# A change to a kernel

A Trainium2 kernel in raw Bass. Each change is traced through the code before it is run; then its result is given, and at the end why.

## The inputs

From the reference program:

~~~python
kernel_name = 'mk_cond_resid_d2_seqx_r4_dc1de0'
~~~

The reference program's inputs, by name, type and shape:

~~~text
x: float32 [16, 256, 256]
cond_64: float32 [16, 64]
mask_BxS_bf1: bool [16, 256]
L0_cond_g_norm: float32 [256]
L0_cond_Wq: float32 [256, 1024]
L0_cond_Wkv: float32 [256, 128]
L0_cond_q_scale: float32 [64]
L0_cond_k_scale: float32 [64]
L0_cond_null_attn_bias: float32 [16]
L0_cond_w0: float32 [1, 256]
L0_cond_b0: float32 [256]
L0_cond_g0: float32 [256]
L0_cond_w1: float32 [256, 256]
L0_cond_b1: float32 [256]
L0_cond_g1: float32 [256]
L0_cond_w2: float32 [256, 16]
L0_cond_b2: float32 [16]
L0_cond_Wout: float32 [1024, 256]
L0_cond_g_out: float32 [256]
L1_cond_wt: float32 [8, 256]
L1_cond_wg: float32 [8, 64]
L1_cond_w_gate: float32 [8, 256, 128]
L1_cond_w_up: float32 [8, 256, 128]
L1_cond_w_down: float32 [8, 128, 256]
L1_cond_sw_gate: float32 [256, 256]
L1_cond_sw_up: float32 [256, 256]
L1_cond_sw_down: float32 [256, 256]
~~~

## The kernel

This version passes the check below. Parts that the changes do not touch are left out, as marked.

~~~python
from contextlib import ExitStack
import numpy as np
import concourse.bass as bass
from concourse import mybir
ALU = mybir.AluOpType
ACT = mybir.ActivationFunctionType
AX = mybir.AxisListType.X
F32 = mybir.dt.float32
BF16 = mybir.dt.bfloat16
F32R = mybir.dt.float32r
U8 = mybir.dt.uint8
U32 = mybir.dt.uint32
I32 = mybir.dt.int32
P = 128
B, N, D = 16, 256, 256
HEADS, DH = 16, 64
PAIRS = HEADS // 2
KC = D // P
E, SHARED = 8, 2
BLOCKS = E + SHARED
COND = 64
NULL_ROWS = 64
TOK = 512
TILES = TOK // P
BB = TOK // N
ROUNDS = B * N // TOK
GROUPS = 4
STEPS = 4
ALL = GROUPS * STEPS
GH = 2 * STEPS
KVN = 2 * DH + HEADS
LN_EPS = 1e-5
# ... lines 33 to 41 stand in the diff
    te.matmul(dst, a_lo, b_hi, start=False, stop=False)
    return te.matmul(dst, a_hi, b_lo, start=False, stop=stop)
class Events:
    def __init__(self, sem, per, base=0):
        self.sem, self.per, self.base = sem, per, base
    def at(self, r, c):
        return r * self.per + (c + self.base)
def need(eng, ev, r, c):
    value = ev.at(r, c)
    if isinstance(value, int) and value <= ev.base:
        return
    eng.wait_ge(ev.sem, value)
def stand(eng, waited):
    eng.sem_inc(waited, 1)
class Chain:
    def __init__(self, ev):
        self.ev, self.r, self.c = ev, 0, 0
    def start(self, r):
        self.r, self.c = r, 0
    def link(self, eng, ins):
        self.c += 1
        assert self.c <= self.ev.per
        ins.then_inc(self.ev.sem, 1)
# ... lines 65 to 73 stand in the diff
    out_t = out.rearrange("(r t p) d -> r p t d", t=TILES, p=P)
    with ExitStack() as ctx:
        def sb(name, shape, dt=F32):
            return ctx.enter_context(nc.sbuf_tensor(name, shape, dt))
        def ps(name, shape):
            return ctx.enter_context(nc.psum_tensor(name, shape, F32))
        def events(name, per, base=0):
# ... lines 81 to 88 stand in the diff
        null_bias = sb("null_bias", [P, HEADS])
        Unull = sb("Unull", [P, D])
# ... lines 91 to 93 left out
        ident = sb("ident", [P, P])
# ... lines 95 to 99 left out
        xnT = [sb(f"xnT_{part}", [P, KC, TOK], F32R) for part in ("hi", "lo")]
# ... lines 101 to 105 left out
        T_SIZE = 2 * GH * (N + 1 + P + 1)
        work = sb("work", [P, T_SIZE])
# ... lines 108 to 114 stand in the diff
              for i in range(2)]
        T0 = [work[:, 2 * GH * (N + 1) + i * GH * (P + 1):2 * GH * (N + 1) + (i + 1) * GH * (P + 1)]
# ... lines 117 to 131 left out
        kss = sb("kss", [P, TILES])
        rk = sb("rk", [P, TILES])
# ... lines 134 to 144 stand in the diff
        lgx = sb("lgx", [P, TILES])
        lgc = sb("lgc", [P, TILES, E])
# ... lines 147 to 153 left out
        oh1 = sb("oh1", [P, TILES, E])
        oh2 = sb("oh2", [P, TILES, E])
# ... lines 156 to 173 stand in the diff
        pst = misc[:, 8:20].rearrange("p (t s) -> p t s", t=2)
        pmv = misc[:, 20:24].rearrange("p (t s) -> p t s", t=2)
# ... lines 176 to 190 left out
        Wq_in = qs[:, 0:KC, :]
        wprod = qs[:, KC:2 * KC, :].rearrange("p c (h d) -> p (c h) d", h=HEADS)
        Wkvn_in = work[:, 4096:4096 + KC * KVN].rearrange("p (c k) -> p c k", c=KC)
        psS = ps("psS", [P, 2, 512])
# ... lines 195 to 202 stand in the diff
        pre_v = events("pre_v", 0)
        pre_p = events("pre_p", 0)
# ... lines 205 to 216 stand in the diff
        mk_done = events("mk_done", 1)
        kss_done = events("kss_done", 1)
# ... lines 219 to 227 left out
        pn_done = events("pn_done", GROUPS)
# ... lines 229 to 235 stand in the diff
        ysum = events("ysum", TILES, 1)
        vchain = {n: Chain(events("v_" + n, k)) for n, k in
# ... lines 238 to 241 left out
        sq_done = events("sq_done", TILES)
# ... lines 243 to 246 left out
        x1T_a = events("x1T_a", 1)
        lex_done = events("lex_done", 1)
        wT_done = events("wT_done", 1)
# ... lines 250 to 255 left out
        hw_done = events("hw_done", E, 1)
# ... lines 257 to 267 left out
        x1T_ps = events("x1T_ps", 2)
# ... lines 269 to 275 stand in the diff
        PRE_SMALL = 16 * 12
# ... lines 277 to 280 left out
        def _(sp):
            sp.sem_inc(wscr_in.sem, wscr_in.base)
            sp.sem_inc(out_in.sem, out_in.base)
            sp.dma_start(rows_b, rows[0:5, :].rearrange("n d -> (n d)").rearrange("(a m) -> a m", a=1)
                         .to_broadcast([P, 5 * D])).then_inc(ld_small.sem, 16)
            sp.dma_start(gout[:], rows[5:6, :].to_broadcast([P, D])).then_inc(ld_small.sem, 16)
            sp.dma_start(smalls_b[:, 0:224], smalls.to_broadcast([P, 224])).then_inc(ld_small.sem, 16)
            sp.dma_start(w1s, w1).then_inc(ld_small.sem, 16)
            sp.dma_start(w2s, w2).then_inc(ld_small.sem, 16)
            sp.dma_start(vnull[0:DH, :], condR[1:2, :].rearrange("a d -> d a")).then_inc(ld_small.sem, 16)
            sp.dma_start(vnull[DH:P, :], condR[1:2, :].rearrange("a d -> d a")).then_inc(ld_small.sem, 16)
            sp.dma_start(gn, gnorm).then_inc(ld_small.sem, 16)
            sp.dma_start(condTs, condT).then_inc(ld_small.sem, 16)
            sp.dma_start(wgTs, wgT).then_inc(ld_small.sem, 16)
            sp.dma_start(Wt[:], wt).then_inc(ld_small.sem, 16)
            sp.dma_start(Wkvn_in[:, :, 0:2 * DH], wkv).then_inc(ld_small.sem, 16)
            def load_norm_x(r):
                need(sp, xn_done, r - 1, TILES)
                stand(sp, waited_sp)
                sp.dma_start(xin[:], x_t[r]).then_inc(xin_in.sem, 16)
            def load_round(r):
                need(sp, mk_done, r - 1, 1)
                stand(sp, waited_sp)
                sp.dma_start(mask8[:], mask[:, bass.ds(r * TOK, TOK)]).then_inc(mask_in.sem, 16)
# ... lines 305 to 311 stand in the diff
                stand(sp, waited_sp)
                sp.dma_start(wscr.ap(), WT[:]).then_inc(wscr_in.sem, 16)
                sp.wait_ge(wscr_in.sem, wscr_in.at(m, 16))
                for e in range(E):
                    if e >= WB_RING:
                        need(sp, hw_done, m, e - WB_RING + 1)
# ... lines 318 to 330 stand in the diff
            sp.wait_ge(pre_d.sem, 16)
            sp.dma_start(bscr2.ap().rearrange("p h j -> h p j"),
                         bass.AP(tensor=bscr, offset=P - 1, ap=[[2 * N, HEADS], [-1, P], [1, N]])) \
# ... lines 334 to 348 stand in the diff
        @block.gpsimd
        def _(pool):
            pool.sem_inc(hw_done.sem, hw_done.base)
            pool.memset(ident[:], 0.0).then_inc(pre_p.sem, 1)
            pool.memset(neghalf[:], -0.5).then_inc(pre_p.sem, 1)
            pool.iota(posi[:], pattern=[[-P, 2]], base=N - 1, channel_multiplier=-1).then_inc(pre_p.sem, 1)
            pool.iota(iota8i[:], pattern=[[1, E]], base=0, channel_multiplier=0).then_inc(pre_p.sem, 1)
# ... lines 356 to 360 left out
            pool.tensor_tensor(nrs, nss, neghalf[:, 0:1], ALU.pow).then_inc(pre_p.sem, 1)
# ... lines 362 to 367 stand in the diff
            def attention(r, moe, following):
                need(pool, kss_done, r, 1)
                pool.tensor_tensor(rk[:], kss[:], neghalf[:, 0:TILES], ALU.pow).then_inc(rk_done.sem, 1)
# ... lines 371 to 391 stand in the diff
                    norm_x(following)
            def weigh(m, k):
# ... lines 394 to 400 stand in the diff
            with pool.Fori(1, ROUNDS - 1) as r:
# ... lines 402 to 406 left out
        def _(act):
            for k, v in enumerate((V_SILU0, V_SILU1)):
                act.wait_ge(pre_v.sem, v)
                act.activation(pe, ph, ACT.Exp, scale=-1.0).then_inc(pre_a.sem, 1)
            def attention(r, moe):
                need(act, xnT_ps, r, 1)
                act.activation(xnT[0][:, 0, :], psT[:, 0, :], ACT.Copy).then_inc(xnT_a.sem, 1)
# ... lines 414 to 422 left out
                for t in range(TILES):
                    if t == 1:
                        need(act, kdT_ps, r, 1)
                        act.activation(KB[0:DH, :, 0, :], psO[0:DH, :].rearrange("p (b j) -> p b j", b=BB),
# ... lines 427 to 441 stand in the diff
                    need(act, qT_ps, r, 2 * t + 1)
# ... lines 443 to 455 stand in the diff
                sl = g % 2
# ... lines 457 to 466 left out
            def turned(r, n):
                need(act, pt1_ps, r, n + 1)
                need(act, pv_ps, r, n - 1)
                act.activation(PT[n % 2][:, :, P:3 * P], psT[:, 0, :].rearrange("p (h c) -> p h c", h=2),
# ... lines 471 to 484 stand in the diff
                act.activation(leaky[k % 2][:], psG[:], ACT.Relu, scale=(1 - LEAKY) / LEAKY) \
                    .then_inc(relu_done.sem, 1)
# ... lines 487 to 495 left out
        def _(dve):
            for ev in (leaky_done, h_done, ysum):
                dve.sem_inc(ev.sem, ev.base)
            count = [0]
            def pre(ins):
                count[0] += 1
                ins.then_inc(pre_v.sem, 1)
                dve.wait_ge(pre_v.sem, count[0])
                return count[0]
# ... lines 505 to 564 left out
            n = pre(dve.tensor_copy(relbuf[:, 0:N], psO[0:HEADS, 0:N]))
# ... lines 566 to 572 stand in the diff
                                      None, ALU.mult))
            pre(dve.tensor_tensor(wprod, Wq_in.rearrange("p c (h d) -> p (c h) d", h=HEADS),
                                  knull.unsqueeze(1).to_broadcast([P, KC * HEADS, DH]), ALU.mult))
            pre(dve.tensor_reduce(wnull, wprod, AX, ALU.add))
            pre(dve.tensor_copy(Wkvn_in[:, :, 2 * DH:], wnull.rearrange("p (c h) -> p c h", c=KC)))
            for src, cols in ((Wkvn_in, slice(0, KVN)), (Wq_in, slice(KVN, KVN + HEADS * DH))):
# ... lines 579 to 585 stand in the diff
                ch = vchain["ln1"]
# ... lines 587 to 591 left out
                stand(dve, waited)
# ... lines 593 to 596 left out
                dve.tensor_scalar(ve[:], mv[:, :, 1], LN_EPS, None, ALU.add).then_inc(ln_var.sem, 1)
            def norm_x(r):
                need(dve, rstd_done, r, 1)
                for t in range(TILES):
                    dve.tensor_scalar(xn[:, t, :], xin[:, t, :], mv[:, t, 0:1], rstd[:, t:t + 1],
                                      ALU.subtract, ALU.mult).then_inc(xn_done.sem, 1)
            def attention(r, moe, following):
                need(dve, xnT_ps, r, 2)
                dve.tensor_copy(xnT[0][:, 1, :], psT[:, 1, :]).then_inc(xnT_v.sem, 1)
                for c, ev in ((0, xnT_a), (1, xnT_v)):
                    need(dve, ev, r, 1)
                    dve.tensor_tensor(xnT[1][:, c, :], psT[:, c, :], xnT[0][:, c, :].bitcast(F32),
                                      ALU.subtract).then_inc(xnT_v.sem, 1)
# ... lines 610 to 617 stand in the diff
                ch.link(dve, dve.tensor_tensor(ksq[:], kvs[:, :, 0:DH], kvs[:, :, 0:DH], ALU.mult))
                ch.link(dve, dve.tensor_reduce(kss[:], ksq[:], AX, ALU.add))
# ... lines 620 to 624 left out
                for i in range(2):
                    ins = dve.tensor_tensor(kd[:, :, i, :], kn[:], qk_scale[:].unsqueeze(1)
# ... lines 627 to 630 left out
                for t in range(TILES):
                    if t == 1:
# ... lines 633 to 640 stand in the diff
                    if t >= 1:
# ... lines 642 to 646 left out
                ch.link(dve, dve.tensor_tensor(null_s[:], null_s[:], null_bias[:].unsqueeze(1)
# ... lines 648 to 668 stand in the diff
                        turned(r, n - LAG)
# ... lines 670 to 679 left out
                stand(dve, waited)
# ... lines 681 to 684 left out
                dve.tensor_scalar(ve2[:], mv2[:, :, 1], LN_EPS, None, ALU.add).then_inc(y_var.sem, 1)
# ... lines 686 to 722 left out
            def scores(r, g, s):
# ... lines 724 to 734 left out
                stand(dve, waited)
# ... lines 736 to 755 left out
            def router(m):
                ch = vchain["router"]
                ch.start(m)
# ... lines 759 to 765 stand in the diff
                dve.tensor_tensor(lgc[:], lg[:], lgx[:].unsqueeze(2).to_broadcast([P, TILES, E]),
                                  ALU.subtract).then_inc(lg_done.sem, 1)
# ... lines 768 to 772 left out
                stand(dve, waited)
# ... lines 774 to 776 left out
                stand(dve, waited)
# ... lines 778 to 790 left out
                ch.link(dve, dve.tensor_tensor(wsel[:], oh1[:], score[:], ALU.mult))
# ... lines 792 to 808 stand in the diff
            with dve.Fori(1, ROUNDS - 1) as r:
# ... lines 810 to 825 stand in the diff
                .then_inc(pre_t.sem, 1)
            for layer in range(2):
                te.wait_ge(pre_v.sem, (V_ACT0, V_ACT1)[layer])
                for t in range(2):
                    for c in range(KC):
                        mm = te.transpose(psS[:, layer, c * N + t * P:c * N + (t + 1) * P],
                                          ph[:, t, c * P:(c + 1) * P], ident[:])
                mm.then_inc(pre_t.sem, 1)
                te.wait_ge(pre_v.sem, (V_HT0, V_HT1)[layer])
                w, n = ((w1s, D), (w2s, HEADS))[layer]
                for t in range(2):
                    for c in range(KC):
                        mm = te.matmul(psT[:, layer, t * n:(t + 1) * n], phT[:, c, t * P:(t + 1) * P],
                                       w[:, c, :], start=(c == 0), stop=(c == KC - 1))
                mm.then_inc(pre_t.sem, 1)
            te.wait_ge(pre_v.sem, V_REL)
# ... lines 842 to 850 stand in the diff
            def attention(r, moe):
                need(te, xn_done, r, TILES)
                for c in range(KC):
                    for t in range(TILES):
                        mm = te.transpose(psT[:, c, t * P:(t + 1) * P], xn[:, t, c * P:(c + 1) * P], ident[:])
                    mm.then_inc(xnT_ps.sem, 1)
# ... lines 857 to 860 left out
                for t in range(TILES):
                    for c in range(KC):
                        mm = products(te, psT[:, t // 2, (t % 2) * 2 * P:(t % 2 + 1) * 2 * P],
                                      [part[:, c, t * P:(t + 1) * P] for part in xnT],
                                      [part[:, c, 0:2 * P] for part in Wqkv], c == 0, c == KC - 1)
                    if t % 2 == 1:
                        mm.then_inc(kv_ps.sem, 1)
# ... lines 868 to 870 left out
                for t in range(TILES):
                    if t == 1:
                        need(te, kvs_done, r, 2)
                        need(te, kd_done, r, 1)
                        for tt in range(TILES):
                            mm = te.transpose(psO[:, tt * P:(tt + 1) * P],
                                              kd[:, tt, :, :].rearrange("p a d -> p (a d)"), ident[:])
# ... lines 878 to 896 stand in the diff
                    need(te, qn_done, r, t + 1)
                    if n >= 4:
                        need(te, qT_a if half == 0 else qT_v, r, t - 1)
                    for q in range(4):
# ... lines 901 to 908 stand in the diff
                need(te, kb_v, r, 1)
                need(te, mk_done, r, 1)
# ... lines 911 to 918 stand in the diff
                        value(r, n - LAG - 1)
# ... lines 920 to 923 left out
                for t in range(TILES):
                    dst = psS[:, t // 2, (t % 2) * D:(t % 2 + 1) * D]
                    for p in range(PAIRS):
# ... lines 927 to 934 stand in the diff
                q0 = bb * N
# ... lines 936 to 944 left out
            def turn(r, n):
# ... lines 946 to 949 left out
                for i in range(2):
                    for j in range(2):
                        mm = te.transpose(psT[:, 0, (2 * i + j) * P:(2 * i + j + 1) * P],
                                          T1[sl][:, 2 * s + i, j * P:(j + 1) * P], ident[:])
                mm.then_inc(pt1_ps.sem, 1)
# ... lines 955 to 957 left out
                for i in range(2):
                    mm = te.transpose(psT[:, 1, i * P:(i + 1) * P], T0[sl][:, 2 * s + i, 0:P], ident[:])
                if s == STEPS - 1:
                    te.transpose(psT[0:GH, 1, 2 * P:3 * P], T0[sl][:, :, P], ident[:])
                    mm = te.transpose(psT[0:GH, 1, 3 * P:4 * P], T1[sl][:, :, N], ident[:])
                mm.then_inc(pt0_ps.sem, 1)
            def value(r, n):
# ... lines 965 to 971 left out
                for i in range(2):
                    mm = te.matmul(psO[i * DH:(i + 1) * DH, P:N], kvs[:, 2 * bb + 1, DH:2 * DH],
                                   PT[n % 2][:, i, N:N + P], start=False, stop=True)
                mm.then_inc(pv_ps.sem, 1)
# ... lines 976 to 1020 stand in the diff
            m = ROUNDS - 1
            turn_x1(m)
# ... lines 1023 to 1030 stand in the diff
    a = {k: np.asarray(v) for k, v in a.items()}
    def chunks(w):
# ... lines 1033 to 1039 stand in the diff
        "condT": cond.T,
        "condR": cond,
        "mask": a["mask_BxS_bf1"].reshape(1, B * N).view(np.uint8),
# ... lines 1043 to 1050 stand in the diff
        "gnorm": a["L0_cond_g_norm"].reshape(KC, P).T,
        "rows": np.stack([a["L0_cond_w0"][0], a["L0_cond_b0"], a["L0_cond_g0"], a["L0_cond_b1"],
# ... lines 1053 to 1068 left out
~~~

## The check

Each version is built for the chip and then run in the instruction-level simulator with its race detector on. The run must end, and the outputs must be finite and agree with the reference within bounds. A version can fail by a data race, a semaphore race, a deadlock, NaN or inf, wrong values, a read of memory that it has not written, or a refusal by the build. The simulator fills memory that was never written with NaN and refuses most reads of bytes that still belong to an earlier tile. The race detector takes semaphore waits and drains, with what follows from them, as order. Queue order serves between TensorE's matmuls and transposes, except in the row-tile case below; on another engine it does not order a compute instruction's write after an earlier compute instruction's read, whatever the distance. It also counts as data races, when nothing orders them, two engines on one PSUM bank and 32-partition quadrant, reads included; two matmuls from different row tiles of one tiling mode into one bank and quadrant; and two Pool instructions in which different Q7 cores both read or both write the same 16 partitions, the cores being counted from each operand's start partition. A wait on an engine's compute instruction covers its earlier compute instructions. Most reads of SBUF or PSUM bytes last written under another tensor's name are refused, padding included.

## Change 1, to the kernel above

~~~diff
--- before.py
+++ after.py
@@ -33,9 +33,13 @@
 BIG = 1e30
 LEAKY = 0.01
 ORDER = list(range(E, BLOCKS)) + list(range(E))
-WB_RING = 4
+WB_RING = 2
+H_RING = 3
+W_RING = 3
 LAG = 4
-AT_STEP = {0: 6, 2: 7, 16: 8, 18: 9}
+GATE_AT = {0: 5, 3: 6, 6: 7, 9: 8, 12: 9}
+UP_AT = {1: 5, 4: 6, 7: 7, 10: 8, 13: 9}
+DOWN_AT = {0: 2, 3: 3, 6: 4, 9: 5, 12: 6, 15: 7, 17: 8, 19: 9}
 def products(te, dst, a, b, start, stop):
     (a_hi, a_lo), (b_hi, b_lo) = a, b
     te.matmul(dst, a_hi, b_hi, start=start, stop=False)
@@ -65,9 +69,10 @@
         eng.wait_ge(self.ev.sem, self.ev.at(self.r, self.c))
     def end(self):
         assert self.c == self.ev.per, (self.c, self.ev.per)
-def attention_moe(nc, x, condT, condR, mask, wq, wkv, wout, wgate, wup, wdown, wt, wgT, gnorm,
+def attention_moe(nc, x, condT, condR, mask, wq, wkv, wout, wgu, wdown, wt, wgT, gnorm,
                   rows, smalls, w1, w2, out):
     wscr = nc.dram_tensor("wscr", (E, TOK), F32, kind="Internal")
+    wexp = nc.dram_tensor("wexp", (BLOCKS, P, 2, 2, KC, P), F32, kind="Internal")
     bscr = nc.dram_tensor("bscr", (HEADS, 2 * N), F32, kind="Internal")
     bscr2 = nc.dram_tensor("bscr2", (P, HEADS, N), F32, kind="Internal")
     x_t = x.rearrange("(r t p) d -> r p t d", t=TILES, p=P)
@@ -81,8 +86,6 @@
             return Events(ctx.enter_context(nc.semaphore(name)), per, base)
         Wqkv = [sb(f"Wqkv_{part}", [P, KC, KVN + HEADS * DH], F32R) for part in ("hi", "lo")]
         Wout = sb("Wout", [P, PAIRS, D])
-        Wg = sb("Wg", [P, KC, BLOCKS, P])
-        Wu = sb("Wu", [P, KC, BLOCKS, P])
         Wd = sb("Wd", [P, BLOCKS, D])
         Wt = sb("Wt", [P, KC, E])
         bias = sb("bias", [P, HEADS, N])
@@ -108,7 +111,7 @@
         qs = work[:, 0:TILES * HEADS * DH].rearrange("p (t c) -> p t c", t=TILES)
         xn = qs[:, 0, :].rearrange("p (t d) -> p t d", t=TILES)
         yo = qs[:, 1, :].rearrange("p (t d) -> p t d", t=TILES)
-        sq = sb("sq", [P, HEADS * DH])
+        sq = work[:, 2 * GH * (N + 1):2 * GH * (N + 1) + HEADS * DH]
         qT = sb("qT", [P, PAIRS, TOK])
         null_s = sb("null_s", [P, TILES, HEADS])
         T1 = [work[:, i * GH * (N + 1):(i + 1) * GH * (N + 1)].rearrange("p (h j) -> p h j", h=GH)
@@ -134,11 +137,12 @@
         kn = sb("kn", [P, TILES, DH])
         qss = sb("qss", [P, TILES, HEADS])
         rq = sb("rq", [P, TILES, HEADS])
-        yn = sq[:].rearrange("p (t d) -> p t d", t=TILES)
+        yn = sq.rearrange("p (t d) -> p t d", t=TILES)
         x1 = sb("x1", [P, TILES, D])
-        x1T = sb("x1T", [P, KC, TOK])
+        x1T = [sb(f"x1T_{part}", [P, KC, TOK], F32R) for part in ("hi", "lo")]
+        Wgu = sb("Wgu", [P, W_RING, 2, 2, KC, P], F32R)
         leaky = [sb(f"leaky{i}", [P, TOK]) for i in range(2)]
-        H = sb("H", [P, BLOCKS, TOK])
+        H = sb("H", [P, H_RING, TOK])
         Wb = sb("Wb", [P, WB_RING, TOK])
         WT = sb("WT", [E, TOK])
         lg = sb("lg", [P, TILES, E])
@@ -156,18 +160,20 @@
         tsum = sb("tsum", [P, TILES])
         trec = sb("trec", [P, TILES])
         wsel = sb("wsel", [P, TILES, E])
+        flatq = qT[:, :, :].rearrange("p q t -> p (q t)")
         flatH = H[:, :, :].rearrange("p b t -> p (b t)")
-        rows_b = flatH[:, 0:5 * D].rearrange("p (n d) -> p n d", n=5)
-        smalls_b = flatH[:, 1280:1536]
-        w1s = flatH[:, 1536:2048].rearrange("p (c d) -> p c d", c=KC)
-        w2s = flatH[:, 2048:2080].rearrange("p (c h) -> p c h", c=KC)
-        ph = flatH[:, 2080:2592].rearrange("p (t d) -> p t d", t=2)
-        pe = flatH[:, 2592:3104].rearrange("p (t d) -> p t d", t=2)
-        phT = flatH[:, 3104:3616].rearrange("p (c n) -> p c n", c=KC)
-        vn_flat = flatH[:, 3616:3616 + PAIRS * NULL_ROWS]
+        rows_b = flatq[:, 0:5 * D].rearrange("p (n d) -> p n d", n=5)
+        smalls_b = flatq[:, 1280:1536]
+        wgu_in = flatq[:, 1536:3584].rearrange("p (s w c m) -> p s w c m", s=4, w=2, c=KC)
+        misc = flatq[:, 3584:4096]
+        w1s = flatH[:, 0:512].rearrange("p (c d) -> p c d", c=KC)
+        ph = flatH[:, 512:1024].rearrange("p (t d) -> p t d", t=2)
+        pe = flatH[:, 1024:1536].rearrange("p (t d) -> p t d", t=2)
+        phT = work[:, 4608:5120].rearrange("p (c n) -> p c n", c=KC)
+        vn_flat = work[:, 5120:5120 + PAIRS * NULL_ROWS]
         vn_cols = vn_flat.rearrange("p (q m) -> p q m", q=PAIRS)
-        relbuf = flatH[0:HEADS, 4128:4128 + 2 * N]
-        misc = flatH[:, 4640:5120]
+        relbuf = work[0:HEADS, 5632:5632 + 2 * N]
+        w2s = misc[:, 480:512].rearrange("p (c h) -> p c h", c=KC)
         vnull = misc[:, 0:1]
         gn = misc[:, 1:3]
         pos = misc[:, 3:5]
@@ -195,8 +201,7 @@
         psT = ps("psT", [P, 2, 512])
         psO = ps("psO", [P, 512])
         psG = ps("psG", [P, 512])
-        psU = ps("psU", [P, 512])
-        psY = ps("psY", [P, 512])
+        psY = ps("psY", [P, 2, 512])
         banks4 = [psS[:, 0, :], psS[:, 1, :], psT[:, 0, :], psT[:, 1, :]]
         ld_w = events("ld_w", 0)
         ld_small = events("ld_small", 0)
@@ -205,12 +210,17 @@
         pre_t = events("pre_t", 0)
         pre_a = events("pre_a", 0)
         pre_d = events("pre_d", 0)
+        wraw_in = [events(f"wraw_in{i}", 0) for i in range(4)]
+        pre_w = events("pre_w", 0)
+        parts_done = events("parts_done", 0)
+        parts_out = [events(f"parts_out{i}", 0) for i in range(W_RING)]
         xin_in = events("xin_in", 16)
         xres_in = events("xres_in", 16)
         mask_in = events("mask_in", 16)
         wscr_in = events("wscr_in", 16, 16)
         wb_in = [events(f"wb_in{i}", 16 * (E // WB_RING)) for i in range(WB_RING)]
         out_in = events("out_in", 16, 16)
+        wgu_ld = [events(f"wgu_ld{i}", 16 * len(range(i, BLOCKS, W_RING))) for i in range(W_RING)]
         ln_var = events("ln_var", 1)
         xn_done = events("xn_done", TILES)
         xnT_v = events("xnT_v", 3)
@@ -229,7 +239,7 @@
         o_done = events("o_done", GROUPS * STEPS)
         y_var = events("y_var", 1)
         x1_done = events("x1_done", TILES)
-        x1T_v = events("x1T_v", 1)
+        x1T_v = events("x1T_v", 3)
         lg_done = events("lg_done", 1)
         leaky_done = events("leaky_done", BLOCKS, 1)
         h_done = events("h_done", BLOCKS, 1)
@@ -269,7 +279,8 @@
         lg_ps = events("lg_ps", 1)
         wT_ps = events("wT_ps", 1)
         g_ps = events("g_ps", BLOCKS)
-        u_ps = events("u_ps", BLOCKS)
+        u_ps = events("u_ps", BLOCKS, W_RING)
+        h_used = events("h_used", BLOCKS - 1)
         down_ps = events("down_ps", TILES)
         waited = ctx.enter_context(nc.semaphore("waited"))
         waited_sp = ctx.enter_context(nc.semaphore("waited_sp"))
@@ -305,7 +316,13 @@
                 need(sp, x1_done, r - 1, TILES)
                 stand(sp, waited_sp)
                 sp.dma_start(xres[:], x_t[r]).then_inc(xres_in.sem, 16)
+            def load_weights(m, k):
+                need(sp, u_ps, m, k + 1 - W_RING)
+                stand(sp, waited_sp)
+                sp.dma_start(Wgu[:, k % W_RING].bitcast(F32), wexp.ap()[ORDER[k]]).then_inc(wgu_ld[k % W_RING].sem, 16)
             def experts(m):
+                for k in range(W_RING, 2 * W_RING):
+                    load_weights(m, k)
                 need(sp, hw_done, m - 1, E)
                 stand(sp, waited_sp)
                 need(sp, wT_done, m, 1)
@@ -318,13 +335,15 @@
                         stand(sp, waited_sp)
                     sp.dma_start(Wb[:, e % WB_RING, :], wscr.ap()[e:e + 1, :].to_broadcast([P, TOK])) \
                         .then_inc(wb_in[e % WB_RING].sem, 16)
+                    if 1 <= e <= BLOCKS - 2 * W_RING:
+                        load_weights(m, 2 * W_RING + e - 1)
             def store(m):
                 need(sp, ysum, m, TILES)
                 stand(sp, waited_sp)
                 sp.dma_start(out_t[m], yo).then_inc(out_in.sem, 16)
             load_norm_x(0)
             load_round(0)
-            for dst, src in ((Wq_in, wq), (Wg[:], wgate), (Wu[:], wup), (Wd[:], wdown), (Wout[:], wout)):
+            for dst, src in ((Wq_in, wq), (Wout[:], wout), (Wd[:], wdown)):
                 sp.dma_start(dst, src).then_inc(ld_w.sem, 16)
             sp.wait_ge(pre_v.sem, V_RB)
             sp.dma_start(bscr.ap(), relbuf).then_inc(pre_d.sem, 16)
@@ -334,15 +353,32 @@
                 .then_inc(pre_d.sem, 16)
             sp.wait_ge(pre_d.sem, 32)
             sp.dma_start(bias[:], bscr2.ap()).then_inc(pre_d.sem, 16)
+            for e in range(BLOCKS + W_RING):
+                if e < BLOCKS:
+                    if e >= 4:
+                        sp.wait_ge(parts_done.sem, e - 3)
+                    sp.dma_start(wgu_in[:, e % 4], wgu[e]).then_inc(wraw_in[e % 4].sem, 16)
+                if e >= W_RING:
+                    sp.wait_ge(parts_done.sem, e - W_RING + 1)
+                    sp.dma_start(wexp.ap()[e - W_RING], Wgu[:, (e - W_RING) % W_RING].bitcast(F32)) \
+                        .then_inc(parts_out[(e - W_RING) % W_RING].sem, 16)
+            for i in range(W_RING):
+                sp.wait_ge(parts_out[i].sem, 16 * len(range(i, BLOCKS, W_RING)))
             load_norm_x(1)
             with sp.Fori(1, ROUNDS - 1) as r:
+                for k in range(W_RING):
+                    load_weights(r - 1, k)
+                load_norm_x(r + 1)
                 load_round(r)
                 experts(r - 1)
-                load_norm_x(r + 1)
                 store(r - 1)
+            for k in range(W_RING):
+                load_weights(ROUNDS - 2, k)
             load_round(ROUNDS - 1)
             experts(ROUNDS - 2)
             store(ROUNDS - 2)
+            for k in range(W_RING):
+                load_weights(ROUNDS - 1, k)
             experts(ROUNDS - 1)
             store(ROUNDS - 1)
             sp.wait_ge(out_in.sem, out_in.at(ROUNDS, 0))
@@ -362,6 +398,15 @@
             for k in (V_VAR0, V_VAR1):
                 pool.wait_ge(pre_v.sem, k)
                 pool.tensor_tensor(prs, pve, neghalf[:, 0:2], ALU.pow).then_inc(pre_p.sem, 1)
+            for e in range(BLOCKS):
+                pool.wait_ge(wraw_in[e % 4].sem, 16 * (e // 4 + 1))
+                if e >= W_RING:
+                    pool.wait_ge(parts_out[e % W_RING].sem, 16 * (e // W_RING))
+                slot = Wgu[:, e % W_RING]
+                pool.tensor_copy(slot[:, 0], wgu_in[:, e % 4]).then_inc(pre_w.sem, 1)
+                pool.wait_ge(pre_w.sem, e + 1)
+                pool.tensor_tensor(slot[:, 1], wgu_in[:, e % 4], slot[:, 0].bitcast(F32), ALU.subtract) \
+                    .then_inc(parts_done.sem, 1)
             def norm_x(r):
                 need(pool, ln_var, r, 1)
                 pool.tensor_tensor(rstd[:], ve[:], neghalf[:, 0:TILES], ALU.pow).then_inc(rstd_done.sem, 1)
@@ -371,21 +416,19 @@
                 for t in range(TILES):
                     need(pool, qss_done, r, t + 1)
                     pool.tensor_tensor(rq[:, t, :], qss[:, t, :], neghalf[:], ALU.pow).then_inc(rq_done.sem, 1)
-                weighed = SHARED
+                if moe is not None:
+                    for k in range(SHARED, 5):
+                        weigh(moe, k)
                 for n in range(ALL):
                     g, st = n // STEPS, n % STEPS
                     sl, hs = g % 2, slice(2 * st, 2 * st + 2)
+                    if moe is not None and n in UP_AT:
+                        weigh(moe, UP_AT[n])
                     need(pool, rden_done, r, n + 1)
                     pool.tensor_tensor(T1[sl][:, hs, :], T1[sl][:, hs, :], rden[sl][:, 1, hs].unsqueeze(2)
                                        .to_broadcast([P, 2, N + 1]), ALU.mult)
                     pool.tensor_tensor(T0[sl][:, hs, :], T0[sl][:, hs, :], rden[sl][:, 0, hs].unsqueeze(2)
                                        .to_broadcast([P, 2, P + 1]), ALU.mult).then_inc(norm_done.sem, 1)
-                    if moe is not None and n % 2 == 1 and weighed < 8:
-                        weigh(moe, weighed)
-                        weighed += 1
-                if moe is not None:
-                    weigh(moe, 8)
-                    weigh(moe, 9)
                 need(pool, y_var, r, 1)
                 pool.tensor_tensor(rstd2[:], ve2[:], neghalf[:, 0:TILES], ALU.pow).then_inc(rstd2_done.sem, 1)
                 if following is not None:
@@ -394,7 +437,7 @@
                 e = ORDER[k]
                 need(pool, h_done, m, k + 1)
                 need(pool, wb_in[e % WB_RING], m, 16 * (e // WB_RING + 1))
-                pool.tensor_tensor(H[:, e, :], H[:, e, :], Wb[:, e % WB_RING, :], ALU.mult) \
+                pool.tensor_tensor(H[:, k % H_RING, :], H[:, k % H_RING, :], Wb[:, e % WB_RING, :], ALU.mult) \
                     .then_inc(hw_done.sem, 1)
             norm_x(0)
             attention(0, None, 1)
@@ -427,15 +470,15 @@
                                        ACT.Copy).then_inc(kb_a.sem, 1)
                     if t == 3 and moe is not None:
                         weights(moe)
+                    if moe is not None:
+                        gate(moe, t)
                     src = (psS if t % 2 == 0 else psT)[:, :, :].rearrange("p a c -> p (a c)")
                     need(act, q_ps, r, t + 1)
                     need(act, qss_done, r, t)
-                    act.activation(sq[:], src, ACT.Square).then_inc(sq_done.sem, 1)
+                    act.activation(sq, src, ACT.Square).then_inc(sq_done.sem, 1)
                     if t == 1 and moe is not None:
                         need(act, out_in, moe, 0)
                     act.activation(qs[:, t, :], src, ACT.Copy).then_inc(qs_done.sem, 1)
-                    if moe is not None:
-                        gate(moe, t)
                 if moe is not None:
                     gate(moe, 4)
                 for t in range(TILES):
@@ -443,13 +486,11 @@
                     act.activation(qT[:, 0:4, t * P:(t + 1) * P],
                                    banks4[2 * t % 4].rearrange("p (q i) -> p q i", q=4), ACT.Copy) \
                         .then_inc(qT_a.sem, 1)
-                if moe is not None:
-                    gate(moe, 5)
                 for n in range(ALL + LAG):
                     if n < ALL:
                         exps(r, n // STEPS, n % STEPS)
-                    if moe is not None and n in AT_STEP:
-                        gate(moe, AT_STEP[n])
+                    if moe is not None and n in GATE_AT:
+                        gate(moe, GATE_AT[n])
                     if n >= LAG:
                         turned(r, n - LAG)
             def exps(r, g, s):
@@ -471,14 +512,14 @@
                                ACT.Copy).then_inc(pt1_done.sem, 1)
             def route(m):
                 need(act, x1T_ps, m, 1)
-                act.activation(x1T[:, 0, :], psG[:], ACT.Copy).then_inc(x1T_a.sem, 1)
+                act.activation(x1T[0][:, 0, :], psG[:], ACT.Copy).then_inc(x1T_a.sem, 1)
             def softmax(m):
                 need(act, lg_done, m, 1)
                 act.activation(lex[:], lgc[:], ACT.Exp, scale=0.5).then_inc(lex_done.sem, 1)
             def weights(m):
                 need(act, wT_ps, m, 1)
                 need(act, wscr_in, m - 1, 16)
-                act.activation(WT[:], psY[0:E, :], ACT.Copy).then_inc(wT_done.sem, 1)
+                act.activation(WT[:], psO[0:E, :], ACT.Copy).then_inc(wT_done.sem, 1)
             def gate(m, k):
                 need(act, g_ps, m, k + 1)
                 need(act, h_done, m, max(k - 1, 0))
@@ -566,7 +607,7 @@
             assert n == V_RB, n
             dve.wait_ge(pre_t.sem, 1)
             pre(dve.tensor_copy(cond_logits[:].rearrange("p b e -> p (b e)"), psG[:, 0:B * E]))
-            dve.wait_ge(ld_w.sem, 80)
+            dve.wait_ge(ld_w.sem, 48)
             for c in range(KC):
                 pre(dve.tensor_scalar(Wq_in[:, c, :], Wq_in[:, c, :], gn[:, c:c + 1], None, ALU.mult))
                 pre(dve.tensor_scalar(Wkvn_in[:, c, 0:2 * DH], Wkvn_in[:, c, 0:2 * DH], gn[:, c:c + 1],
@@ -579,7 +620,7 @@
                 pre(dve.tensor_copy(Wqkv[0][:, :, cols], src))
                 pre(dve.tensor_tensor(Wqkv[1][:, :, cols], src, Wqkv[0][:, :, cols].bitcast(F32), ALU.subtract))
             dve.wait_ge(pre_t.sem, 7)
-            n = pre(dve.tensor_copy(Unull[0:NULL_ROWS, :], psU[0:NULL_ROWS, 0:D]))
+            n = pre(dve.tensor_copy(Unull[0:NULL_ROWS, :], psY[0:NULL_ROWS, 0, 0:D]))
             assert n == V_ALL, n
             dve.wait_ge(pre_d.sem, 48)
             def norm_stats(r):
@@ -610,8 +651,7 @@
                 need(dve, mask_in, r, 16)
                 dve.tensor_scalar(MK[0:1, :], mask8[:], -BIG, BIG, ALU.mult, ALU.add).then_inc(mk_done.sem, 1)
                 if moe is not None:
-                    need(dve, x1T_ps, moe, 2)
-                    dve.tensor_copy(x1T[:, 1, :], psU[:]).then_inc(x1T_v.sem, 1)
+                    x1_parts(moe)
                 ch = vchain["knorm"]
                 ch.start(r)
                 need(dve, kvs_done, r, 2)
@@ -633,8 +673,10 @@
                         need(dve, kdT_ps, r, 1)
                         dve.tensor_copy(KB[DH:P, :, 1, :], psO[DH:P, :].rearrange("p (b j) -> p b j", b=BB)) \
                             .then_inc(kb_v.sem, 1)
+                    if moe is not None:
+                        leak(moe, t)
                     need(dve, sq_done, r, t + 1)
-                    dve.tensor_reduce(qss[:, t, :], sq[:].rearrange("p (h d) -> p h d", h=HEADS), AX, ALU.add) \
+                    dve.tensor_reduce(qss[:, t, :], sq.rearrange("p (h d) -> p h d", h=HEADS), AX, ALU.add) \
                         .then_inc(qss_done.sem, 1)
                     if moe is not None:
                         hidden(moe, t)
@@ -648,21 +690,22 @@
                                                .to_broadcast([P, TILES, HEADS]), ALU.add))
                 ch.end()
                 if moe is not None:
+                    leak(moe, 4)
                     hidden(moe, 4)
                 for t in range(TILES):
                     need(dve, qT_ps, r, 2 * t + 2)
                     dve.tensor_copy(qT[:, 4:8, t * P:(t + 1) * P],
                                     banks4[(2 * t + 1) % 4].rearrange("p (q i) -> p q i", q=4)) \
                         .then_inc(qT_v.sem, 1)
-                if moe is not None:
-                    hidden(moe, 5)
                 for n in range(ALL + LAG + 1):
                     if n < ALL:
                         if n % STEPS == 0:
                             null_scores(r, n // STEPS)
                         scores(r, n // STEPS, n % STEPS)
-                    if moe is not None and n in AT_STEP:
-                        hidden(moe, AT_STEP[n])
+                    if moe is not None and n in GATE_AT:
+                        leak(moe, GATE_AT[n])
+                    if moe is not None and n in UP_AT:
+                        hidden(moe, UP_AT[n])
                     if 1 <= n <= ALL:
                         rdens(r, n - 1)
                     if LAG <= n < ALL + LAG:
@@ -759,7 +802,7 @@
                 need(dve, lg_ps, m, 1)
                 ch.link(dve, dve.tensor_tensor(
                     lg[:].rearrange("p (b t) e -> p b t e", b=BB),
-                    psY[:, 0:TILES * E].rearrange("p (b t e) -> p b t e", b=BB, e=E),
+                    psG[:, 0:TILES * E].rearrange("p (b t e) -> p b t e", b=BB, e=E),
                     cond_logits[:, bass.ds(m * BB, BB), :].unsqueeze(2).to_broadcast([P, BB, TILES // BB, E]),
                     ALU.add))
                 ch.link(dve, dve.tensor_reduce(lgx[:], lg[:], AX, ALU.max))
@@ -792,17 +835,27 @@
                 ch.link(dve, dve.tensor_tensor(oh2[:], wsel[:], trec[:].unsqueeze(2)
                                                .to_broadcast([P, TILES, E]), ALU.mult))
                 ch.end()
-            def hidden(m, k):
+            def x1_parts(m):
+                need(dve, x1T_ps, m, 2)
+                dve.tensor_copy(x1T[0][:, 1, :], psO[:]).then_inc(x1T_v.sem, 1)
+                for c, bank, ev in ((0, psG, x1T_a), (1, psO, x1T_v)):
+                    need(dve, ev, m, 1)
+                    dve.tensor_tensor(x1T[1][:, c, :], bank[:], x1T[0][:, c, :].bitcast(F32),
+                                      ALU.subtract).then_inc(x1T_v.sem, 1)
+            def leak(m, k):
                 need(dve, relu_done, m, k + 1)
                 dve.tensor_tensor(leaky[k % 2][:], psG[:], leaky[k % 2][:], ALU.add).then_inc(leaky_done.sem, 1)
+            def hidden(m, k):
                 need(dve, u_ps, m, k + 1)
                 need(dve, leaky_done, m, k + 1)
-                dve.scalar_tensor_tensor(H[:, ORDER[k], :], psU[:], LEAKY, leaky[k % 2][:],
+                if k >= H_RING:
+                    need(dve, h_used, m, k + 1 - H_RING)
+                dve.scalar_tensor_tensor(H[:, k % H_RING, :], psG[:], LEAKY, leaky[k % 2][:],
                                          ALU.mult, ALU.mult).then_inc(h_done.sem, 1)
             def sums(m, t):
-                need(dve, down_ps, m, t + 1)
-                dve.tensor_tensor(yo[:, t, :], x1[:, t, :], (psY, psG, psU, psY)[t][:, 0:D], ALU.add) \
-                    .then_inc(ysum.sem, 1)
+                need(dve, down_ps, m, t // 2 * 2 + 2)
+                dve.tensor_tensor(yo[:, t, :], x1[:, t, :], psY[:, t // 2, (t % 2) * D:(t % 2 + 1) * D],
+                                  ALU.add).then_inc(ysum.sem, 1)
             norm_stats(0)
             norm_x(0)
             attention(0, None, 1)
@@ -810,16 +863,17 @@
                 attention(r, r - 1, r + 1)
             attention(ROUNDS - 1, ROUNDS - 2, None)
             m = ROUNDS - 1
-            need(dve, x1T_ps, m, 2)
-            dve.tensor_copy(x1T[:, 1, :], psU[:]).then_inc(x1T_v.sem, 1)
+            x1_parts(m)
             router(m)
             for k in range(BLOCKS):
+                leak(m, k)
                 hidden(m, k)
             need(dve, out_in, m, 0)
             for t in range(TILES):
                 sums(m, t)
         @block.tensor
         def _(te):
+            te.sem_inc(u_ps.sem, u_ps.base)
             te.wait_ge(pre_v.sem, V_CX)
             te.wait_ge(pre_p.sem, 5)
             te.matmul(psG[:, 0:B * E], ones64, condx.rearrange("p b e -> p (b e)"), start=True, stop=True) \
@@ -842,9 +896,9 @@
             for t in range(2):
                 mm = te.transpose(psO[0:HEADS, t * P:(t + 1) * P], relb[:, t, :], ident[:])
             mm.then_inc(pre_t.sem, 1)
-            te.wait_ge(ld_w.sem, 80)
+            te.wait_ge(ld_w.sem, 48)
             for p in range(PAIRS):
-                mm = te.matmul(psU[0:NULL_ROWS, 0:D], vn_cols[:, p, :], Wout[:, p, :], start=(p == 0),
+                mm = te.matmul(psY[0:NULL_ROWS, 0, 0:D], vn_cols[:, p, :], Wout[:, p, :], start=(p == 0),
                                stop=(p == PAIRS - 1))
             mm.then_inc(pre_t.sem, 1)
             te.wait_ge(pre_v.sem, V_ALL)
@@ -878,19 +932,24 @@
                         mm.then_inc(kdT_ps.sem, 1)
                     if t == 3 and moe is not None:
                         turn_weights(moe)
+                        down(moe, 0)
                     if t >= 2:
                         need(te, qs_done, r, t - 1)
                     bank = psS if t % 2 == 0 else psT
                     for half in range(2):
+                        if half == 1 and moe is not None:
+                            gate(moe, t)
                         for c in range(KC):
                             mm = products(te, bank[:, half, :], [part[:, c, t * P:(t + 1) * P] for part in xnT],
                                           [part[:, c, KVN + half * 512:KVN + (half + 1) * 512] for part in Wqkv],
                                           c == 0, c == KC - 1)
                     mm.then_inc(q_ps.sem, 1)
                     if moe is not None:
-                        expert(moe, t)
+                        up(moe, t)
                 if moe is not None:
-                    expert(moe, 4)
+                    gate(moe, 4)
+                    down(moe, 1)
+                    up(moe, 4)
                 need(te, qs_done, r, TILES)
                 for n in range(2 * TILES):
                     t, half = n // 2, n % 2
@@ -901,8 +960,6 @@
                         mm = te.transpose(banks4[n % 4][:, q * P:(q + 1) * P],
                                           qs[:, t, (4 * half + q) * P:(4 * half + q + 1) * P], ident[:])
                     mm.then_inc(qT_ps.sem, 1)
-                if moe is not None:
-                    expert(moe, 5)
                 need(te, qT_a, r, TILES)
                 need(te, qT_v, r, TILES)
                 need(te, kb_a, r, 1)
@@ -911,8 +968,15 @@
                 for n in range(ALL + LAG + 1):
                     if n < ALL:
                         score(r, n // STEPS, n % STEPS)
-                    if moe is not None and n in AT_STEP:
-                        expert(moe, AT_STEP[n])
+                    if moe is not None:
+                        if n in GATE_AT:
+                            gate(moe, GATE_AT[n])
+                        if n in UP_AT:
+                            up(moe, UP_AT[n])
+                        if n in DOWN_AT:
+                            down(moe, DOWN_AT[n])
+                    if n == LAG and moe is not None:
+                        need(te, wT_done, moe, 1)
                     if LAG <= n < ALL + LAG:
                         turn(r, n - LAG)
                     if n > LAG:
@@ -927,8 +991,6 @@
                         te.matmul(dst, qT[:, p, t * P:(t + 1) * P], Wout[:, p, :], start=(p == 0), stop=False)
                     te.matmul(dst, PNT[:, t * P:(t + 1) * P], Unull[:], start=False, stop=True) \
                         .then_inc(wo_ps.sem, 1)
-                if moe is not None:
-                    down(moe)
             def score(r, g, s):
                 bb, p = g // 2, STEPS * (g % 2) + s
                 n = g * STEPS + s
@@ -976,45 +1038,52 @@
             def turn_x1(m):
                 need(te, x1_done, m, TILES)
                 need(te, ysum, m - 1, TILES)
-                for c, bank in ((0, psG), (1, psU)):
+                for c, bank in ((0, psG), (1, psO)):
                     for t in range(TILES):
                         mm = te.transpose(bank[:, t * P:(t + 1) * P], x1[:, t, c * P:(c + 1) * P], ident[:])
                     mm.then_inc(x1T_ps.sem, 1)
             def logits(m):
-                need(te, x1T_a, m, 1)
-                need(te, x1T_v, m, 1)
-                for t in range(TILES):
-                    for c in range(KC):
-                        mm = te.matmul(psY[:, t * E:(t + 1) * E], x1T[:, c, t * P:(t + 1) * P], Wt[:, c, :],
-                                       start=(c == 0), stop=(c == KC - 1))
+                need(te, x1T_v, m, 3)
+                for t in range(TILES):
+                    for i, part in enumerate(x1T):
+                        for c in range(KC):
+                            mm = te.matmul(psG[:, t * E:(t + 1) * E], part[:, c, t * P:(t + 1) * P].bitcast(F32),
+                                           Wt[:, c, :], start=(i == c == 0), stop=(i == 1 and c == KC - 1))
                 mm.then_inc(lg_ps.sem, 1)
             def turn_weights(m):
                 te.wait_ge(vchain["router"].ev.sem, vchain["router"].ev.at(m, vchain["router"].ev.per))
                 for t in range(TILES):
-                    mm = te.transpose(psY[0:E, t * P:(t + 1) * P], oh2[:, t, :], ident[:])
+                    mm = te.transpose(psO[0:E, t * P:(t + 1) * P], oh2[:, t, :], ident[:])
                 mm.then_inc(wT_ps.sem, 1)
-            def expert(m, k):
-                e = ORDER[k]
-                need(te, leaky_done, m, k)
+            def gate_up(m, k, w):
                 for c in range(KC):
-                    mm = te.matmul(psG[:], Wg[:, c, e, :], x1T[:, c, :], start=(c == 0), stop=(c == KC - 1))
-                mm.then_inc(g_ps.sem, 1)
+                    mm = products(te, psG[:], [Wgu[:, k % W_RING, part, w, c, :] for part in range(2)],
+                                  [part[:, c, :] for part in x1T], c == 0, c == KC - 1)
+                return mm
+            def gate(m, k):
+                need(te, wgu_ld[k % W_RING], m, 16 * (k // W_RING + 1))
+                if k == 0:
+                    te.wait_ge(vchain["router"].ev.sem, vchain["router"].ev.at(m, 1))
                 need(te, h_done, m, k)
-                for c in range(KC):
-                    mm = te.matmul(psU[:], Wu[:, c, e, :], x1T[:, c, :], start=(c == 0), stop=(c == KC - 1))
-                mm.then_inc(u_ps.sem, 1)
-            def down(m):
-                need(te, leaky_done, m, BLOCKS)
-                need(te, h_done, m, BLOCKS)
-                need(te, hw_done, m, E)
-                need(te, wT_done, m, 1)
-                for t in range(TILES):
-                    if t == TILES - 1:
-                        need(te, ysum, m, 1)
-                    for k, e in enumerate(ORDER):
-                        mm = te.matmul((psY, psG, psU, psY)[t][:, 0:D], H[:, e, t * P:(t + 1) * P], Wd[:, e, :],
-                                       start=(k == 0), stop=(k == BLOCKS - 1))
-                    mm.then_inc(down_ps.sem, 1)
+                gate_up(m, k, 0).then_inc(g_ps.sem, 1)
+            def up(m, k):
+                need(te, leaky_done, m, k + 1)
+                gate_up(m, k, 1).then_inc(u_ps.sem, 1)
+            def down(m, k):
+                if k < SHARED:
+                    need(te, h_done, m, k + 1)
+                else:
+                    need(te, hw_done, m, k + 1 - SHARED)
+                if k == 0:
+                    need(te, ysum, m - 1, TILES)
+                for t in range(TILES):
+                    mm = te.matmul(psY[:, t // 2, (t % 2) * D:(t % 2 + 1) * D],
+                                   H[:, k % H_RING, t * P:(t + 1) * P], Wd[:, ORDER[k], :],
+                                   start=(k == 0 and t % 2 == 0), stop=(k == BLOCKS - 1), skip_group_check=True)
+                    if k == BLOCKS - 1:
+                        mm.then_inc(down_ps.sem, 1)
+                if k < BLOCKS - 1:
+                    mm.then_inc(h_used.sem, 1)
             attention(0, None)
             with te.Fori(1, ROUNDS) as r:
                 attention(r, r - 1)
@@ -1023,8 +1092,12 @@
             logits(m)
             turn_weights(m)
             for k in range(BLOCKS):
-                expert(m, k)
-            down(m)
+                gate(m, k)
+                if k >= 2:
+                    down(m, k - 2)
+                up(m, k)
+            down(m, BLOCKS - 2)
+            down(m, BLOCKS - 1)
 def kernel(**a):
     import concourse.bacc as bacc
     from concourse.bass_utils import run_bass_kernel_spmd
@@ -1033,7 +1106,7 @@
         return w.reshape(-1, P, w.shape[-1]).transpose(1, 0, 2)
     def blocks(w, shared):
         both = np.concatenate([w, shared.reshape(D, SHARED, P).transpose(1, 0, 2)])
-        return both.reshape(BLOCKS, KC, P, P).transpose(2, 1, 0, 3)
+        return both.reshape(BLOCKS, KC, P, P).transpose(0, 2, 1, 3)
     cond = a["cond_64"]
     arrays = {
         "x": a["x"].reshape(B * N, D),
@@ -1043,8 +1116,8 @@
         "wq": chunks(a["L0_cond_Wq"]),
         "wkv": chunks(a["L0_cond_Wkv"]),
         "wout": chunks(a["L0_cond_Wout"]),
-        "wgate": blocks(a["L1_cond_w_gate"], a["L1_cond_sw_gate"]),
-        "wup": blocks(a["L1_cond_w_up"], a["L1_cond_sw_up"]),
+        "wgu": np.stack([blocks(a["L1_cond_w_gate"], a["L1_cond_sw_gate"]),
+                         blocks(a["L1_cond_w_up"], a["L1_cond_sw_up"])], 2),
         "wdown": np.concatenate([a["L1_cond_w_down"], a["L1_cond_sw_down"].reshape(SHARED, P, D)]).transpose(1, 0, 2),
         "wt": chunks(a["L1_cond_wt"].T),
         "wgT": a["L1_cond_wg"].T,
~~~

### Trace

1. Hunk list.
- Constants: WB_RING 4→2; new H_RING=3, W_RING=3; GATE_AT, UP_AT, DOWN_AT replace AT_STEP.
- Arguments: `wgu` replaces two weights. `wexp` DRAM is added.
- SBUF: Wg and Wu go. `sq` and `yn` move into work[4112:5136]. x1T becomes two F32R parts, Wgu is a 3-slot ring, H has 3 slots. Setup views move to qT, H and work.
- PSUM: psU goes, psY gets two banks.
- Semaphores: wraw_in, pre_w, parts_done, parts_out, wgu_ld, h_used; u_ps base 3; x1T_v per 3.
- SP: load_weights, the split spill loop, and load_norm_x moved earlier.
- Pool: the split loop, weigh at UP_AT, H index k%3.
- ACT: gate placement, psO for WT.
- DVE: x1_parts, leak/hidden split, sums from psY.
- TE: gate/up/down per block, logits in psG, weights turned in psO.
- Host: the layout of wgu.

2. Space. Removed: 20480 (Wg, Wu) + 4096 (sq) + 14336 (H) + 4096 (Wb) bytes per partition. Added: 4096 (x1T lo) + 12288 (Wgu). The total shrinks. PSUM: 2+2+1+1+2 = 8 banks, exactly what exists.

3. Setup views. H is 1536 wide: w1s, ph, pe end at 1536. qT is 4096 wide: rows_b to 1280, smalls_b to 1536, wgu_in to 3584, misc to 4096 with w2s in its last 32 columns. work is 6176 wide: Wkvn_in 4096:4384, phT 4608:5120, vn_flat to 5632, relbuf to 6144. No overlap with Wq_in or wprod (0:4096). Does attention(0) overwrite qT while Pool still reads wgu_in? The qT writes need qT_ps, behind qn_done, which needs rq_done from Pool, queued after the split loop. That chain orders them.

4. Split loop. Load e waits parts_done ≥ e-3, so e=4 waits for block 0. Spill of block 0 is issued at e=3 after parts_done ≥ 1. Pool e=3 waits parts_out[0] ≥ 16, then copies, waits pre_w ≥ 4 and subtracts. Last: block 9 waits wraw_in[1] ≥ 48 and parts_out[0] ≥ 48 (blocks 0, 3, 6). SP's closing waits are 64, 48, 48. Each semaphore has one DMA in flight, and wexp is complete before the first reload. Shapes: wgu[e] is [P,2,KC,P], slot[:,0] the same.

5. Does the weight ring survive 10 not being a multiple of 3? `need(sp, u_ps, m, k + 1 - W_RING)` for k=0 gives count 10m-2, yet slot 0 was last read by block 9 of m-1, needing 10m. Alone this is too weak. But SP has already executed store(m-1), which waits ysum(m-1, 4). Those sums come after hidden(9), which waited for up(9). So slot 0 is free. k=1 needs block 7 and k=2 block 8; both are covered. At m=0 the waits are 1, 2, 3 against base 3. wgu_ld per is 64, 48, 48; block 9 waits 64 in its round.

6. psG. gate(k) waits h_done(k); ACT relu reads, DVE leak follows relu_done, up waits leaky_done(k+1), hidden reads after u_ps. All accesses alternate. For k=0, logits in psG are read by the router's first link, which gate(0) awaits. logits waits x1T_v 3, itself after x1T_a, so ACT's and DVE's reads of the transposes are over. The gate(0) wait requires router to start before DVE's t loop; that loop's printed lines hold no router call, and its place is in the left-out lines.

7. psO. kdT at t=1 waits kd_done, after x1_parts on DVE. turn_weights at t=3 overwrites kdT: are both KB copies finished? TE passed gate(2), which waits h_done 2. hidden(1) is after the DVE KB copy, and its relu(1) follows the ACT KB copy. Both are ordered. The turned weights in psO are read by ACT, and value(), first at n=5, comes after the new wT_done wait at n=4.

8. H ring. hidden(3) needs h_used 1 (down(0), t=3), hidden(4) needs down(1), issued before up(4). hidden(5) at n=1 needs down(2) at n=0, which needs hw_done 1; Pool does weigh(2..4) before its n loop. Middle: hidden(7) at n=7 needs down(4) at n=6, hw_done 3, already weighed. Last: hidden(9) at n=13 needs down(6) at n=12, hw_done 5, from weigh(6) at Pool n=4. At a new round, slot 0 was read by down(9); down_ps in sums covers it. h_used counts 9 and its per is 9.

9. SP against these. load(3..5) wait ups 0..2. Wb e=2 waits hw_done 1; load(6) at e=1 waits up(3); load(7), (8), (9) wait up(4), (5), (6). up(5) at n=1 does not need load(8). Pool weigh(4) needs Wb e=2, which follows load(6): up(3) is past. weigh(6) at n=4 needs Wb e=4, behind load(8) and up(5), reached at n=1. TE turn(0) at n=4 needs Pool norm 0, behind rdens(0) at DVE n=1, after hidden(5). No cycle. In the tail, down(k-2) lies between gate and up: at k=5, down(3) needs hw 2, Wb e=1, loaded. It drains too.

10. psY. start only at k=0, t even. By the Trainium skill's PSUM page the clear takes the whole bank across the written quadrants, so t=1 and t=3 overwrite on first write and then accumulate. Down(0) waits ysum(m-1). sums waits down_ps 2 or 4, so no read meets a write of its bank.

11. sq in T0. Square at t=0 waits q_ps, behind the old T0 transposes on TE, which waited for Pool's norm. T0[0] exps come after scores, behind qn_done and thus the last qss reduce. yn is written after Wout, so T0 reads are over. yo (1024:2048) lies in T1[0]; its last reader is turn(11) at n=15, and down(9) at n=19 follows it; turn(15) reads T1[1] from 2056. This earlier down_ps remains sufficient.

12. Numerics and operands. logits adds hi and lo as fp32 times Wt. gate_up uses three F32R products, matching `products`. Remaining concern: Wgu is filled by DMA under `.bitcast(F32)` and then read as F32R by matmul. The bytes were rounded by Pool beforehand, so values are sound; the Trainium skill does not say whether a builder check objects. Pool touches only SBUF here.

13. Weighing. No fault follows from printed lines. The riskiest access is load_weights(m,0) into slot 0 with a count two short, closed by `need(sp, ysum, m, TILES)` in the preceding store. The forecast is a pass, with residual risk in unseen lines and the F32R bitcast.

Verdict before the run: it passes the check (chance of passing: 80 in 100).

### Result

The version passed the check.

## Why change 1 passed

A near version failed with a data race:

~~~text
PsumBankConflict: PSUM bank conflict (core 0): DVE READ(psY) and the earlier PE WRITE(psY) both use PSUM bank 6, partitions 0-31, and nothing orders them: the earlier instruction is PE instruction #4601 and engine DVE is only synchronized with PE instructions through #4600.
Prior Instruction I-4849 :  PE Matmult out=[dt.float32@psY_set+256:[[1024, 128], [1, 256]]] in=[dt.float32@Wd_set+1792:[[2560, 128], [1, 256]], dt.float32@H_set+128:[[1536, 128], [1, 128]]] start_tensor_calc=False stop_tensor_calc=True tile_size=(128, 128) tile_position=(0, 0)  update:S[down_ps]++1
[cut]
~~~

From that version to this one:

~~~diff
--- before.py
+++ after.py
@@ -854,5 +854,5 @@
                                          ALU.mult, ALU.mult).then_inc(h_done.sem, 1)
             def sums(m, t):
-                need(dve, down_ps, m, t + 1)
+                need(dve, down_ps, m, t // 2 * 2 + 2)
                 dve.tensor_tensor(yo[:, t, :], x1[:, t, :], psY[:, t // 2, (t % 2) * D:(t % 2 + 1) * D],
                                   ALU.add).then_inc(ysum.sem, 1)
~~~

The near version broke at the end of a round, where the outputs of the four token tiles now share two banks. `psY = ps("psY", [P, 2, 512])` puts t=0 and t=1 in one bank and t=2 and t=3 in the other. `down` increments `down_ps` once for each t, at k = BLOCKS - 1. In the old code t=0, 1 and 2 each had a bank of their own, and t=3 reused psY only after `need(te, ysum, m, 1)`. A count of t + 1 was therefore enough there.

In the near version `need(dve, down_ps, m, t + 1)` lets the t=0 sum start after one increment, while TensorE may still be writing t=1 into the same bank. The message shows this: the write at `psY_set+256` that updates `down_ps` is PE instruction #4601, and DVE is ordered only through #4600. The same gap stands at t=2 against t=3 (not run on its own). `t // 2 * 2 + 2` gives 2, 2, 4, 4, so both writers of a bank have finished before either is read.

The columns are disjoint, so the rule is about the bank and quadrant. It comes from the message and the PSUM page of the Trainium skill. That page reports that such a pair raises `PSUM_COLLISION`, with wrong data in colliding reads.

On a chip. No chip run of this version is shown, and a pass in the simulator leaves that open.

The trace in hindsight. The forecast was right. Step 10 decided the bank question: it states that `sums` waits for 2 or 4, so no read meets a write of its bank. Step 13 ranked the weight ring as riskier, but the near version broke at `psY`. 

The pass settles, for this build and simulator, the F32R bitcast doubt of step 12. It also settles the `gate(0)` doubt of step 6, which rested on left-out lines for the place of the router call. Step 7's order for `value` stands in printed lines: the `wT_done` wait at n == LAG comes before the first call, at n = 5. Step 11's ordering of `sq` and T0 rests partly on left-out lines of `exps` and `turn`.

To carry over. When results that had separate PSUM banks are packed two to a bank, check that each reader's wait covers the last TensorE write to that bank and quadrant, not only the write of its own columns, or that the later write itself waits for the reader.
